# A change to a kernel

A Trainium2 kernel in raw Bass. Each change is traced through the code before it is run; then its result is given, and at the end why.

## The inputs

From the reference program:

~~~python
kernel_name = 'mk_cond_seq_d2_seqx_r4_d7c5d6'
~~~

The reference program's inputs, by name, type and shape:

~~~text
x: float32 [64, 64, 512]
itok_B_17_1546: int32 [64]
itok_B_1_2: int32 [64]
_lenS: int32 [64]
L0_cond_Wq: float32 [512, 512]
L0_cond_Wk: float32 [512, 512]
L0_cond_Wv: float32 [512, 512]
L0_cond_Wp: float32 [512, 512]
L0_cond_bp: float32 [512]
L0_cond_cW1: float32 [512, 2048]
L0_cond_cb1: float32 [2048]
L0_cond_cW2: float32 [2048, 512]
L0_cond_cb2: float32 [512]
L0_cond_mW1: float32 [1024, 2048]
L0_cond_mb1: float32 [2048]
L0_cond_mW2: float32 [2048, 512]
L0_cond_mb2: float32 [512]
L1_cond_W_down: float32 [3, 512, 256]
L1_cond_b_down: float32 [3, 256]
L1_cond_W_up: float32 [3, 256, 512]
L1_cond_b_up: float32 [3, 512]
L1_cond_gamma: float32 [3, 512]
L1_cond_beta: float32 [3, 512]
~~~

## The kernel

This version passes the check below. Parts that the changes do not touch are left out, as marked.

~~~python
from contextlib import ExitStack
import concourse.bass as bass
from concourse import mybir
P = 128
F32 = mybir.dt.float32
F32R = mybir.dt.float32r
I32 = mybir.dt.int32
ALU = mybir.AluOpType
ACT = mybir.ActivationFunctionType
AX_X = mybir.AxisListType.X
B, S, D = 64, 64, 512
H = 4 * D
R, KD = 3, 256
TOK = 512
NT = B * S // TOK
BT = TOK // S
DC = D // P
JH = H // P
NP = TOK // P
SCALE = float(D) ** -0.5
# ... lines 21 to 23 left out
QT, QA, QC, QM = DC, DC, JH, 2 * JH
# ... lines 25 to 28 left out
LATE = B - BT
NG = 2 * R
NPAIR = B // 2 + 2 * ((R - 1) // 2)
NSLOT = 2 * NPAIR
UNROLL = 4
LOOPS = (NPAIR - 3) // UNROLL
CB1, MB1, BP, CB2, MB2 = 0, JH, 2 * JH, 2 * JH + DC, 2 * JH + 2 * DC
NBIAS = 2 * JH + 3 * DC
def program(nc, xT, xk, w1c, w1m, w2c, w2m, wqT, wkT, wvT, wp, bias, target, role,
            wd, wu, bd, bu, gamma, beta, out):
    wa_dram = nc.dram_tensor("wa_blocks", (2 * DC, P, D), F32).ap()
    z_dram = nc.dram_tensor("z_by_batch", (B, P, DC * S), F32).ap()
    ctx = ExitStack()
    with ctx:
        def sb(name, shape, dt=F32, on=ctx):
# ... lines 44 to 49 stand in the diff
        ident = sb("ident", [P, P])
        ident_r = sb("ident_r", [P, P], F32R)
        iota_p = sb("iota_p", [P, DC])
        iota_f = sb("iota_f", [P, NSLOT])
        ohb = sb("ohb", [P, DC, B])
        first_t = sb("first_t", [1, NPAIR], I32)
        second_t = sb("second_t", [1, NPAIR], I32)
        role_t = sb("role_t", [1, NPAIR], I32)
        brow = sb("brow", [2, R, KD + D], F32R)
        mhalf = sb("mhalf", [P, 1])
        ones2f = sb("ones2f", [2, P])
# ... lines 61 to 74 stand in the diff
        h_hi, h_lo = hl("h", [P, 2, TOK], main)
        w2_hi, w2_lo = hl("w2", [P, W2_RING, D], main)
        w2_st = sb("w2_st", [P, W2_RING, D], on=main)
        w1_st = sb("w1_st", [P, W1_STAGE, D], on=main)
        w1_hi, w1_lo = hl("w1", [P, W1_RING, D], main)
        a_hi, a_lo = hl("a", [P, DC, TOK], main)
        c_hi, c_lo = hl("c", [P, DC, TOK], main)
        xr = sb("xr", [P, DC, TOK], on=main)
        zb = sb("zb", [P, BT, DC, S], on=main)
        hf = sb("hf", [P, 2, TOK], on=main)
        mx = sb("mx", [P, 1], on=main)
        nmx = sb("nmx", [P, 1], on=main)
        rs = sb("rs", [P, 1], on=main)
# ... lines 88 to 114 stand in the diff
        wu_hi, wu_lo = hl("wu", [P, R, KD // P, D])
        with ExitStack() as staging:
            l1_st = sb("l1_st", [P, R, DC * KD], on=staging)
        z_hi, z_lo = hl("z", [P, 4, DC, P])
        zs = sb("zs", [P, 4, 2, DC, S])
# ... lines 120 to 134 left out
        def bank(name):
            return ctx.enter_context(nc.psum_tensor(name, [P, 512], F32))
        hb = [bank("hb0"), bank("hb1")]
# ... lines 138 to 145 stand in the diff
        w1_loaded = [sem(f"w1_loaded{k}") for k in range(W1_STAGE)]
        w2_loaded = [sem(f"w2_loaded{k}") for k in range(W2_RING)]
        w1_hi_s, w1_lo_s = sem("w1_hi_split"), sem("w1_lo_split")
        w2_hi_s, w2_lo_s = sem("w2_hi_split"), sem("w2_lo_split")
# ... lines 150 to 162 stand in the diff
        const_in, const_s, pool_c = sem("constants_loaded"), sem("dve_constants"), sem("pool_constants")
        ohb_s, zero_p = sem("onehot_bias"), sem("p_exp_zeroed")
        qk_loaded = [sem(f"wq_wk_loaded{k}") for k in range(DC)]
        wv_loaded, wp_loaded = sem("wv_loaded"), sem("wp_loaded")
        qw_hi, qw_lo = sem("projection_hi"), sem("projection_lo")
        wa_mm, wa_out, wa_stored = sem("product_mm"), sem("product_out"), sem("product_stored")
        sort_in, sort_v, sort_mm, sorted_s = sem("roles_loaded"), sem("sort_vector"), sem("sort_mm"), sem("order_ready")
        l1_loaded, l1_hi, l1_lo = [sem("down_loaded"), sem("up_loaded")], sem("adapter_hi"), sem("adapter_lo")
        rows_loaded = sem("bias_rows_loaded")
        row_hi, row_lo, row_in = sem("bias_row_hi"), sem("bias_row_lo"), sem("bias_row_moved")
        gb_loaded, ones_s, mhalf_s = sem("gamma_beta_loaded"), sem("ones_ready"), sem("minus_half")
        zl = [sem(f"z_loaded{k}") for k in range(4)]
        zh_s, zl_s = sem("z_hi_split"), sem("z_lo_split")
        d_mm, gelu_s, ht_mm, ht_hi_s, ht_lo_s = sem("down_mm"), sem("gelu_done"), sem("ht_mm"), sem("ht_hi_ready"), sem("ht_lo_ready")
        u_mm, st_s, mv_s, ve_s = sem("up_mm"), sem("stats"), sem("mean_var"), sem("var_eps")
        rstd_s, nb_s, yn_s, yg_s, yo_s = sem("rstd"), sem("neg_mean_rstd"), sem("normalised"), sem("times_gamma"), sem("row_ready")
# ... lines 179 to 204 stand in the diff
            sp.wait_ge(wa_stored, 32)
            def load_w1(q, k, src, reuse=True):
# ... lines 207 to 284 left out
            for m in range(sp_loops * UNROLL, NPAIR):
                unit(m, m % 4, m + 6 < NPAIR)
            for s in range(2):
                uses = (NPAIR + 1 - s) // 2
                sp.wait_ge(b_stored[s], 16 * uses)
# ... lines 290 to 295 stand in the diff
            pool.wait_ge(pool_c, 2)
            pool.wait_ge(mhalf_s, 1)
            nc.gpsimd.affine_select(out=ident[:], in_=ident[:], compare_op=ALU.not_equal, fill=1.0,
                                    base=0, pattern=[[-1, P]], channel_multiplier=1).then_inc(pool_c, 1)
            nc.gpsimd.affine_select(out=before[:], in_=before[:], compare_op=ALU.is_gt, fill=0.0,
                                    base=0, pattern=[[1, B]], channel_multiplier=-1).then_inc(pool_c, 1)
            nc.gpsimd.iota(iota_p[:], pattern=[[P, DC]], base=0, channel_multiplier=1,
                           allow_small_or_imprecise_dtypes=True).then_inc(pool_c, 1)
            nc.gpsimd.iota(iota_f[:], pattern=[[1, NSLOT]], base=0, channel_multiplier=0,
                           allow_small_or_imprecise_dtypes=True).then_inc(pool_c, 1)
            nc.gpsimd.iota(even[:], pattern=[[2, B // 2]], base=0, channel_multiplier=0,
                           allow_small_or_imprecise_dtypes=True).then_inc(pool_c, 1)
# ... lines 308 to 322 stand in the diff
                    pool.wait_ge(xk_lo_s, i * NP + (NP + p - 1))
                    load_xk(i + 1, p)
                pool.wait_ge(x_lo_s, i * DC + 2 * DC)
                nxt = (i + 2) % NT
                pool.dma_start(x_st[:], xT[bass.ds(nxt, 1)].rearrange("o p c n -> (o p) c n")).then_inc(x_loaded, 16)
# ... lines 328 to 331 left out
                pool.dma_start(xr[:], xT[bass.ds(i + 1, 1)].rearrange("o p c n -> (o p) c n")).then_inc(xr_loaded, 16)
            pool.wait_ge(x_lo_s, (NT + 1) * DC)
            pool.dma_start(l1_st[:], wd.rearrange("p r k n -> p r (k n)")).then_inc(l1_loaded[0], 16)
            pool.wait_ge(l1_lo, R)
# ... lines 336 to 363 left out
            store_first(NPAIR - 1, (NPAIR - 1) % 2)
            for s in range(2):
                pool.wait_ge(a_stored[s], 16 * ((NPAIR + 1 - s) // 2))
        @block.scalar
# ... lines 368 to 377 stand in the diff
                else:
                    act.wait_ge(w1_loaded[k % W1_STAGE], (q - 2 * DC - k % W1_STAGE) * (16 // W1_STAGE) + 16)
                nc.scalar.copy(w1_hi[:, k % W1_RING, :], w1_st[:, k % W1_STAGE, :]).then_inc(w1_hi_s, 1)
            def split_w2(n, k):
                act.wait_ge(w2_loaded[k % W2_RING], (n - k % W2_RING) * (16 // W2_RING) + 16)
# ... lines 383 to 416 stand in the diff
                    nc.scalar.activation(a_hi[:, c, :], hb[c % 2][:], ACT.Identity,
                                         bias=bcol(BP + c)).then_inc(h_hi_s, 1)
                    split_w1(q + c + W1_AHEAD, pos + c + W1_AHEAD)
            def gelu(g, j, col):
# ... lines 421 to 423 left out
                nc.scalar.activation(hf[:, j % 2, :], hb[j % 2][:], ACT.Gelu,
                                     bias=bcol(col + j)).then_inc(h_hi_s, 1)
            def stage_c(g, q, pos, n, x_next):
                for j in range(JH):
                    split_w1(q + j + W1_AHEAD, pos + j + W1_AHEAD)
                    gelu(g, j, CB1)
                    split_w2(n + j + 1, j + 1)
                    if 4 <= j < 4 + DC:
                        split_x(x_next, j - 4)
# ... lines 433 to 446 left out
            def split_l1(j):
                for load, w, j0 in ((0, wd_hi, 4), (1, wu_hi, 10)):
                    if j0 <= j < j0 + R:
                        act.wait_ge(l1_loaded[load], 16)
                        nc.scalar.copy(w[:, j - j0].rearrange("p k n -> p (k n)"), l1_st[:, j - j0, :]).then_inc(l1_hi, 1)
            def split_z(n, slot):
                if isinstance(n, int) and n < 2:
                    act.wait_ge(l1_lo, 2 * R)
                act.wait_ge(zl[slot], (n - slot) * 8 + 32)
                nc.scalar.copy(z_hi[:, slot].rearrange("p c (k s) -> p c k s", k=2),
                               zs[:, slot].rearrange("p k c s -> p c k s")).then_inc(zh_s, 1)
            def cms_hi(t):
                for c in range(DC):
                    act.wait_ge(cf_s, t * DC + c + 1)
# ... lines 461 to 480 stand in the diff
                split_w1(QT + QA + j + W1_AHEAD, j + W1_AHEAD)
                gelu(2 * DC, j, CB1)
                if j == 0:
                    act.wait_ge(w2_loaded[1], 16)
                    nc.scalar.copy(w2_hi[:, 1, :], w2_st[:, 1, :]).then_inc(w2_hi_s, 1)
# ... lines 486 to 506 left out
            def gelu_pair(n, slot):
                act.wait_ge(d_mm, n + 1)
                nc.scalar.activation(hs[:, slot, :], d_ps[slot][:, 0:KD], ACT.Gelu).then_inc(gelu_s, 1)
            def normalise(n, slot):
                act.wait_ge(nb_s, n + 1)
                nc.scalar.activation(yn[:, slot, :], u_ps[slot][:], ACT.Identity, bias=nbias[:, slot:slot + 1],
                                     scale=rstd[:, slot:slot + 1]).then_inc(yn_s, 1)
# ... lines 514 to 522 stand in the diff
                        act.wait_ge(u_mm, n)
                    split_z(n + 3, (u + 3) % 4)
            gelu_pair(0, 0)
# ... lines 526 to 535 left out
        def _(dve):
            nc.vector.memset(pe_[:], 0.0).then_inc(zero_p, 1)
            nc.vector.memset(ones[:], 1.0).then_inc(const_s, 1)
            dve.wait_ge(pool_c, 7)
            nc.vector.tensor_copy(ident_r[:], ident[:]).then_inc(const_s, 1)
# ... lines 541 to 557 stand in the diff
                    dve.wait_ge(w1_lo_s, DC)
# ... lines 559 to 587 stand in the diff
                    link(nc.vector.tensor_scalar(flags[:], even[:], y_bank[0:B, NG + r:NG + r + 1], None, ALU.is_lt))
                    link(nc.vector.reduce_sum(half[:, r:r + 1], flags[:], AX_X))
                link(nc.vector.memset(start[:, 0:1], 0.0))
                for r in range(1, NG):
                    link(nc.vector.scalar_tensor_tensor(out=start[:, r:r + 1], in0=half[:, r - 1:r], scalar=2.0,
# ... lines 593 to 597 left out
            def sort_pairs():
# ... lines 599 to 606 left out
                nc.vector.tensor_copy(first_t[:], pick[:, 0]).then_inc(sorted_s, 1)
                nc.vector.tensor_copy(role_t[:], pick[:, 1]).then_inc(sorted_s, 1)
                nc.vector.tensor_copy(second_t[:], pick[:, 2]).then_inc(sorted_s, 1)
            def split_w1(q, k):
                dve.wait_ge(w1_hi_s, q + 1)
                nc.vector.tensor_tensor(w1_lo[:, k % W1_RING, :], w1_st[:, k % W1_STAGE, :],
                                        f32(w1_hi[:, k % W1_RING, :]), ALU.subtract).then_inc(w1_lo_s, 1)
            def split_w2(n, k):
                dve.wait_ge(w2_hi_s, n + 1)
                nc.vector.tensor_tensor(w2_lo[:, k % W2_RING, :], w2_st[:, k % W2_RING, :],
                                        f32(w2_hi[:, k % W2_RING, :]), ALU.subtract).then_inc(w2_lo_s, 1)
            def split_x(t, c):
# ... lines 619 to 631 stand in the diff
                nc.vector.reciprocal(rinv[:], rs[:]).then_inc(rinv_s, 1)
                dve.wait_ge(rinv_s, m + 1)
                nc.vector.tensor_scalar(pn[:], pe_[:], rinv[:], None, ALU.mult).then_inc(pn_s, 1)
            def split_xk(m, p):
# ... lines 636 to 659 stand in the diff
                                        ALU.subtract).then_inc(h_lo_s, 1)
            def stage_a(g, q, pos, between=None):
                for c in range(DC):
                    dve.wait_ge(h_hi_s, g + c + 1)
                    nc.vector.scalar_tensor_tensor(out=a_lo[:, c, :], in0=hb[c % 2][:], scalar=bcol(BP + c),
                                                   in1=f32(a_hi[:, c, :]), op0=ALU.add,
                                                   op1=ALU.subtract).then_inc(h_lo_s, 1)
# ... lines 667 to 675 left out
            def stage_c(g, q, pos, n, x_next, more={}):
                for j in range(JH):
                    split_w1(q + j + W1_AHEAD, pos + j + W1_AHEAD)
                    h_lo_half(g, j)
                    split_w2(n + j + 1, j + 1)
                    if 4 <= j < 4 + DC:
                        split_x(x_next, j - 4)
                    if j in more:
                        more[j]()
# ... lines 685 to 723 left out
            def add_x(t, c):
                dve.wait_ge(cf_s, t * DC + c + 1)
                dve.wait_ge(xr_loaded, t * 16 + 16)
                nc.vector.tensor_tensor(xr[:, c, :], xr[:, c, :], cf[:, c, :], ALU.add).then_inc(xr_sum, 1)
            def cms_lo(t, c):
                dve.wait_ge(c_hi_s, t * DC + c + 1)
                nc.vector.tensor_tensor(c_lo[:, c, :], cf[:, c, :], f32(c_hi[:, c, :]),
                                        ALU.subtract).then_inc(c_lo_s, 1)
            def z_chunk(t, c, n_end):
# ... lines 733 to 735 left out
                nc.vector.scalar_tensor_tensor(out=zt[:, c % 2, :], in0=acc[c][:], scalar=bcol(MB2 + c),
                                               in1=xr[:, c, :], op0=ALU.add, op1=ALU.add).then_inc(zt_s, 1)
                dve.wait_ge(zt_s, t * DC + c + 1)
                nc.vector.tensor_scalar(zb[:, :, c, :], batches(zt[:, c % 2, :]), 0.0, 1.0,
# ... lines 740 to 759 stand in the diff
                q = i * Q_ITER + Q_PRE
                n = i * (2 * JH) + JH
                t_lo_half(g, 0)
                split_w1(q + W1_AHEAD, W1_AHEAD)
# ... lines 764 to 847 left out
        def _(pe):
            def mm3(ps, w, x, first, last):
                nc.tensor.matmul(ps, w[0], x[0], start=first, stop=False)
                nc.tensor.matmul(ps, w[0], x[1], start=False, stop=False)
                return nc.tensor.matmul(ps, w[1], x[0], start=False, stop=last)
            def chunk(pair, k, cols):
                return [half[:, k, cols] for half in pair]
            ALL = slice(0, TOK)
            def w1_block(k, c):
                cols = slice(c * P, (c + 1) * P)
# ... lines 858 to 870 stand in the diff
                nc.tensor.matmul(y_bank[0:B, 0:NG], before[:], onehot[:], start=True, stop=True).then_inc(sort_mm, 1)
                nc.tensor.matmul(y_bank[0:B, NG:2 * NG], ones[:], onehot[:], start=True, stop=True).then_inc(sort_mm, 1)
            def sort_gather():
                pe.wait_ge(sort_v, 8 + 2 * NG + 1 + (NG - 1) + 4)
                for v in range(3):
                    ins = nc.tensor.matmul(y_bank[0:1, 64 + v * NSLOT:64 + (v + 1) * NSLOT], batch_f[:, v:v + 1],
                                           slot1[:], start=True, stop=True)
                ins.then_inc(sort_mm, 1)
            def project(g, c, w, x, first=None):
# ... lines 880 to 883 left out
                for k in range(DC):
                    ins = mm3(hb[c % 2][:], w1_block(w + c, k), chunk(x, k, ALL), k == 0, k == DC - 1)
                ins.then_inc(h_mm, 1)
            def half_step(pos, bank, kq, x, first, last, ready=None):
                for k in range(DC):
                    if ready is not None and k in (0, DC - 1):
                        pe.wait_ge(h_lo_s, ready - (k == 0))
                    ins = mm3(hb[bank][:], w1_block(pos + kq, k), chunk(x, k, ALL), first and k == 0, last and k == DC - 1)
                if last:
                    ins.then_inc(h_mm, 1)
            def second_layer(g_next, j, free=None):
                pe.wait_ge(h_lo_s, g_next)
                if free is not None:
                    pe.wait_ge(*free)
                for c in range(DC):
                    cols = slice(c * P, (c + 1) * P)
# ... lines 900 to 926 stand in the diff
                    if j:
                        second_layer(g + j, j - 1, free if j == 1 else None)
                    if j in more:
                        more[j]()
            def stage_m(g, pos, t, pair, flush=None):
# ... lines 932 to 936 left out
                half_step(pos, 1, 2, (a_hi, a_lo), True, False)
# ... lines 938 to 965 stand in the diff
            with pe.Fori(0, NT - 1) as i:
                g = i * G_ITER + G_PRE
                pe.wait_ge(x_lo_s, i * DC + 2 * DC)
                project(g, 0, 0, (x_hi, x_lo))
                second_layer(g, JH - 1)
                for c in range(1, DC):
# ... lines 972 to 978 stand in the diff
                    project(ga, c, QT + QM, (y_hi, y_lo))
                stage_c(ga + DC, (zt_s, i * DC + DC))
            g = (NT - 1) * G_ITER + G_PRE
            stage_m(g, 0, NT - 1, None, flush=lambda: second_layer(g, JH - 1))
# ... lines 983 to 989 stand in the diff
                return ap[:, bass.ds(r, 1)].rearrange("p o n -> p (o n)")
            def down(n, u):
# ... lines 992 to 995 left out
                for k in range(DC):
                    w = [rows(half[:, :, k, :], r) for half in (wd_hi, wd_lo)]
                    ins = mm3(ps, (z_hi[:, u % 4, k, :], z_lo[:, u % 4, k, :]), w, False, k == DC - 1)
                ins.then_inc(d_mm, 1)
            def turn(n, u, reuse):
                r = pair_role(n)
                pe.wait_ge(gelu_s, n + 1)
                for k in range(KD // P):
                    ins = nc.tensor.transpose(ht_ps[u % 2][:, k * P:(k + 1) * P], hs[:, u % 2, k * P:(k + 1) * P],
# ... lines 1005 to 1017 left out
            def up(n, u, r):
                pe.wait_ge(ht_lo_s, n + 1)
                for k in range(KD // P):
                    w = [rows(half[:, :, k, :], r) for half in (wu_hi, wu_lo)]
                    cols = slice(k * P, (k + 1) * P)
                    ins = mm3(u_ps[u % 2][:], (ht_hi[:, u % 2, cols], ht_lo[:, u % 2, cols]), w, False,
# ... lines 1024 to 1038 left out
def kernel(**inputs):
# ... lines 1040 to 1043 left out
    def rows(w):
# ... lines 1045 to 1077 left out
~~~

## The check

Each version is built for the chip and then run in the instruction-level simulator with its race detector on. The run must end, and the outputs must be finite and agree with the reference within bounds. A version can fail by a data race, a semaphore race, a deadlock, NaN or inf, wrong values, a read of memory that it has not written, or a refusal by the build. The simulator fills memory that was never written with NaN and refuses most reads of bytes that still belong to an earlier tile. The race detector takes semaphore waits and drains, with what follows from them, as order. Queue order serves between TensorE's matmuls and transposes, except in the row-tile case below; on another engine it does not order a compute instruction's write after an earlier compute instruction's read, whatever the distance. It also counts as data races, when nothing orders them, two engines on one PSUM bank and 32-partition quadrant, reads included; two matmuls from different row tiles of one tiling mode into one bank and quadrant; and two Pool instructions in which different Q7 cores both read or both write the same 16 partitions, the cores being counted from each operand's start partition. A wait on an engine's compute instruction covers its earlier compute instructions. Most reads of SBUF or PSUM bytes last written under another tensor's name are refused, padding included.

## Change 1, to the kernel above

~~~diff
--- before.py
+++ after.py
@@ -44,6 +44,8 @@
             return on.enter_context(nc.sbuf_tensor(name, shape, dt))
         def sem(name):
             return ctx.enter_context(nc.semaphore(name))
+        def f32(ap):
+            return ap.bitcast(F32)
         def hl(name, shape, on=ctx):
             return sb(name + "_hi", shape, F32R, on), sb(name + "_lo", shape, F32R, on)
         bias_sb = sb("bias_sb", [P, NBIAS])
@@ -61,14 +63,34 @@
         ones2 = sb("ones2", [2, P], F32R)
         early = ExitStack()
         x_st = sb("x_st", [P, DC, TOK], on=early)
-        x_hi, x_lo = hl("x", [P, DC, TOK], early)
+        x_hl = sb("x_hi_lo", [P, 2, DC, TOK], F32R, early)
+        x_hi, x_lo = x_hl[:, 0], x_hl[:, 1]
         xk_st = sb("xk_st", [P, 2, D], on=early)
         xk_hi, xk_lo = hl("xk", [P, D], early)
         t_hi, t_lo = hl("t", [P, DC, TOK], early)
         y_hi, y_lo = hl("y", [P, DC, TOK], early)
-        with ExitStack() as rows_made:
-            brow_f = sb("brow_f", [1, R, KD + D], on=rows_made)
-            brow_lo = sb("brow_lo", [1, R, KD + D], F32R, rows_made)
+        with ExitStack() as tile0:
+            role_i = sb("role_i", [B, 1], I32, tile0)
+            role_f = sb("role_f", [B, 1], on=tile0)
+            batch_f = sb("batch_f", [B, 3], on=tile0)
+            group_f = sb("group_f", [B, 1], on=tile0)
+            onehot = sb("onehot", [B, NG], on=tile0)
+            before = sb("before", [B, B], on=tile0)
+            ones = sb("ones", [B, B], on=tile0)
+            even = sb("even", [B, B // 2], on=tile0)
+            flags = sb("flags", [B, B // 2], on=tile0)
+            half = sb("half", [B, NG], on=tile0)
+            start = sb("start", [B, NG], on=tile0)
+            rank_r = sb("rank_r", [B, NG], on=tile0)
+            rank = sb("rank", [B, 1], on=tile0)
+            slot1 = sb("slot1", [B, NSLOT], on=tile0)
+            slots = sb("slots", [1, 3, NPAIR, 2], on=tile0)
+            empty = sb("empty", [1, NPAIR, 2], on=tile0)
+            fill = sb("fill", [1, 3, NPAIR], on=tile0)
+            pick = sb("pick", [1, 3, NPAIR], on=tile0)
+            rows_f = sb("rows_f", [R, KD + D], on=tile0)
+            rows_hi, rows_lo = hl("rows", [R, KD + D], tile0)
+            wv_st = sb("wv_st", [P, DC, D], on=tile0)
         main = ExitStack()
         cf = sb("cf", [P, DC, TOK], on=main)
         zt = sb("zt", [P, 2, TOK], on=main)
@@ -88,27 +110,11 @@
         rinv = sb("rinv", [P, 1], on=main)
         pe_ = sb("p_exp", [P, P], on=main)
         pn = sb("p_norm", [P, P], on=main)
-        pt_hi, pt_lo = hl("pt", [P, P], main)
+        s_sb = sb("s_sb", [P, S], on=main)
+        y_sb = sb("y_sb", [P, DC, P], on=main)
+        pt_hl = sb("pt_hi_lo", [P, 2, P], F32R, main)
         tgt_i = sb("tgt_i", [P, B], I32, main)
         tgt_f = sb("tgt_f", [P, B], on=main)
-        role_i = sb("role_i", [B, 1], I32, main)
-        role_f = sb("role_f", [B, 1], on=main)
-        batch_f = sb("batch_f", [B, 3], on=main)
-        group_f = sb("group_f", [B, 1], on=main)
-        onehot = sb("onehot", [B, NG], on=main)
-        before = sb("before", [B, B], on=main)
-        ones = sb("ones", [B, B], on=main)
-        even = sb("even", [B, B // 2], on=main)
-        flags = sb("flags", [B, B // 2], on=main)
-        half = sb("half", [B, NG], on=main)
-        start = sb("start", [B, NG], on=main)
-        rank_r = sb("rank_r", [B, NG], on=main)
-        rank = sb("rank", [B, 1], on=main)
-        slot1 = sb("slot1", [B, NSLOT], on=main)
-        slots = sb("slots", [1, 3, NPAIR, 2], on=main)
-        empty = sb("empty", [1, NPAIR, 2], on=main)
-        fill = sb("fill", [1, 3, NPAIR], on=main)
-        pick = sb("pick", [1, 3, NPAIR], on=main)
         main.close()
         early.close()
         wd_hi, wd_lo = hl("wd", [P, R, DC, KD])
@@ -138,8 +144,16 @@
         acc = [bank(f"acc{c}") for c in range(DC)]
         sp_bank = bank("scores")
         y_bank = bank("yb")
-        s_ps = sp_bank[:, 0:P]
-        pt_ps = sp_bank[:, P:2 * P]
+        def s_parts(bank):
+            return bank[:, 0:2 * P].rearrange("p (h n) -> p h n", h=2)
+        def pt_part(bank):
+            return bank[:, 2 * P:3 * P]
+        def y_parts(bank):
+            return bank[:].rearrange("p (c h n) -> p c h n", c=2, h=2)
+        s_banks = [sp_bank]
+        y_banks = [y_bank, y_bank]
+        s_banks0 = [sp_bank, hb[1]]
+        y_banks0 = [y_bank, hb[0]]
         d_ps = hb
         ht_ps = [sp_bank, y_bank]
         u_ps = acc
@@ -150,13 +164,14 @@
         h_mm = sem("h_mm")
         h_hi_s, h_lo_s = sem("h_hi_ready"), sem("h_lo_ready")
         acc_mm = sem("acc_mm")
+        x0_loaded = sem("x_of_tile0_loaded")
         x_loaded, x_hi_s, x_lo_s = sem("x_loaded"), sem("x_hi_split"), sem("x_lo_split")
         xk_loaded = [sem("xk_loaded0"), sem("xk_loaded1")]
         xk_hi_s, xk_lo_s = sem("xk_hi_split"), sem("xk_lo_split")
-        s_mm, mx_s, nmx_s, exp_s = sem("scores_mm"), sem("row_max"), sem("neg_max"), sem("exp_done")
+        s_mm, s_sum, mx_s, nmx_s, exp_s = sem("scores_mm"), sem("scores_summed"), sem("row_max"), sem("neg_max"), sem("exp_done")
         rinv_s, pn_s = sem("row_inverse"), sem("p_normalised")
         pt_mm, pt_hi_s, pt_lo_s = sem("pt_mm"), sem("pt_hi_ready"), sem("pt_lo_ready")
-        y_mm, y_hi_s, y_lo_s = sem("y_mm"), sem("y_hi_ready"), sem("y_lo_ready")
+        y_mm, y_sum, y_hi_s, y_lo_s = sem("y_mm"), sem("y_summed"), sem("y_hi_ready"), sem("y_lo_ready")
         cf_s, c_hi_s, c_lo_s = sem("cms_f32"), sem("cms_hi_ready"), sem("cms_lo_ready")
         xr_loaded, xr_sum = sem("xr_loaded"), sem("xr_summed")
         zt_s, z_ready, z_stored = sem("z_unclipped"), sem("z_ready"), sem("z_stored")
@@ -179,26 +194,24 @@
         a_stored = [sem("first_stored0"), sem("first_stored1")]
         b_stored = [sem("second_stored0"), sem("second_stored1")]
         zb_rows = zb[:].rearrange("p b c s -> p (b c s)").rearrange("p (k n) -> p k n", k=DC)
-        def f32(ap):
-            return ap.bitcast(F32)
         def bcol(col):
             return bias_sb[:, col:col + 1]
         block = ctx.enter_context(nc.Block())
         @block.sync
         def _(sp):
             for k in range(DC):
-                sp.dma_start(x_st[:, k, :], wqT[:, k, :]).then_inc(qk_loaded[k], 16)
+                sp.dma_start(xr[:, k, :], wqT[:, k, :]).then_inc(qk_loaded[k], 16)
                 sp.dma_start(zb_rows[:, k, :], wkT[:, k, :]).then_inc(qk_loaded[k], 16)
-            sp.dma_start(brow_f[:, :, 0:KD], bd).then_inc(rows_loaded, 16)
-            sp.dma_start(brow_f[:, :, KD:KD + D], bu).then_inc(rows_loaded, 16)
+            sp.dma_start(x_st[:], xT[0]).then_inc(x0_loaded, 16)
+            sp.dma_start(wv_st[:], wvT).then_inc(wv_loaded, 16)
             sp.dma_start(role_i[:], role).then_inc(sort_in, 16)
             sp.dma_start(bias_sb[:], bias).then_inc(const_in, 16)
             sp.dma_start(tgt_i[:], target.to_broadcast([P, B])).then_inc(const_in, 16)
-            sp.dma_start(xr[:], wvT).then_inc(wv_loaded, 16)
             sp.wait_ge(qw_lo, 2 * DC)
             sp.dma_start(zb_rows, wp).then_inc(wp_loaded, 16)
-            sp.wait_ge(row_lo, 1)
-            sp.dma_start(f32(brow[1:2]), f32(brow_lo[:])).then_inc(row_in, 16)
+            for r in range(R):
+                sp.dma_start(f32(brow[0:1, r, :]), f32(rows_hi[r:r + 1, :])).then_inc(row_in, 16)
+                sp.dma_start(f32(brow[1:2, r, :]), f32(rows_lo[r:r + 1, :])).then_inc(row_in, 16)
             for k in range(2):
                 sp.wait_ge(wa_out, DC * (k + 1))
                 sp.dma_start(wa_dram[k * DC:(k + 1) * DC].rearrange("j p n -> p j n"), w1_st[:]).then_inc(wa_stored, 16)
@@ -290,6 +303,8 @@
                 sp.wait_ge(a_stored[s], 16 * uses)
         @block.gpsimd
         def _(pool):
+            pool.dma_start(rows_f[:, 0:KD], bd).then_inc(rows_loaded, 16)
+            pool.dma_start(rows_f[:, KD:KD + D], bu).then_inc(rows_loaded, 16)
             nc.gpsimd.memset(ident[:], 0.0).then_inc(pool_c, 1)
             nc.gpsimd.memset(before[:], 1.0).then_inc(pool_c, 1)
             nc.gpsimd.memset(mhalf[:], -0.5).then_inc(mhalf_s, 1)
@@ -308,15 +323,12 @@
             def load_xk(t, p):
                 pool.dma_start(xk_st[:, p % 2, :], xk[bass.ds(t * NP + p, 1)].rearrange("o p d -> (o p) d")
                                ).then_inc(xk_loaded[p % 2], 16)
-            pool.wait_ge(qw_lo, 2 * DC)
-            pool.dma_start(x_st[:], xT[0]).then_inc(x_loaded, 16)
-            pool.wait_ge(qw_lo, 2 * DC + 1)
-            pool.dma_start(xr[:], xT[0]).then_inc(xr_loaded, 16)
+            pool.wait_ge(x0_loaded, 16)
             for p in range(NP):
                 if p >= 2:
                     pool.wait_ge(xk_lo_s, p - 1)
                 pool.dma_start(xk_st[:, p % 2, :], xk[p]).then_inc(xk_loaded[p % 2], 16)
-            pool.wait_ge(x_lo_s, DC)
+            pool.dma_start(xr[:], xT[0]).then_inc(xr_loaded, 16)
             pool.dma_start(x_st[:], xT[1]).then_inc(x_loaded, 16)
             with pool.Fori(0, NT - 1) as i:
                 for p in range(NP):
@@ -368,10 +380,8 @@
         def _(act):
             for k in range(DC):
                 act.wait_ge(qk_loaded[k], 32)
-                nc.scalar.copy(t_hi[:, k, :], x_st[:, k, :]).then_inc(qw_hi, 1)
+                nc.scalar.copy(t_hi[:, k, :], xr[:, k, :]).then_inc(qw_hi, 1)
                 nc.scalar.copy(y_hi[:, k, :], zb_rows[:, k, :]).then_inc(qw_hi, 1)
-            act.wait_ge(wv_loaded, 16)
-            nc.scalar.copy(a_hi[:], xr[:]).then_inc(qw_hi, 1)
             def split_w1(q, k):
                 if isinstance(q, int) and q < 2 * DC:
                     act.wait_ge(wa_out, DC if q < DC else 2 * DC)
@@ -383,34 +393,37 @@
                 act.wait_ge(acc_mm, n - 1)
                 nc.scalar.copy(w2_hi[:, k % W2_RING, :], w2_st[:, k % W2_RING, :]).then_inc(w2_hi_s, 1)
             def split_x(t, c):
-                act.wait_ge(x_loaded, t * 16 + 16)
+                if isinstance(t, int) and t == 0:
+                    act.wait_ge(x0_loaded, 16)
+                else:
+                    act.wait_ge(x_loaded, t * 16)
                 nc.scalar.copy(x_hi[:, c, :], x_st[:, c, :]).then_inc(x_hi_s, 1)
             def softmax(m):
                 act.wait_ge(nmx_s, m + 1)
                 for k in range(2):
                     r = slice(k * S, (k + 1) * S)
-                    ins = nc.scalar.activation(pe_[r, r], s_ps[r, r], ACT.Exp, bias=nmx[r, :], scale=SCALE,
+                    ins = nc.scalar.activation(pe_[r, r], s_sb[r, :], ACT.Exp, bias=nmx[r, :], scale=SCALE,
                                                accum_out=rs[r, :])
                 ins.then_inc(exp_s, 1)
             def split_xk(m, p):
                 act.wait_ge(xk_loaded[p % 2], (m - p % 2) * 8 + 16)
                 nc.scalar.copy(xk_hi[:], xk_st[:, p % 2, :]).then_inc(xk_hi_s, 1)
-            def split_pt(m):
+            def split_pt(m, bank):
                 act.wait_ge(pt_mm, m + 1)
-                nc.scalar.copy(pt_hi[:], pt_ps).then_inc(pt_hi_s, 1)
-            def split_y(m, p):
-                act.wait_ge(y_mm, m + 1)
-                nc.scalar.copy(y_hi[:, :, p * P:(p + 1) * P],
-                               y_bank[:].rearrange("p (c n) -> p c n", c=DC)).then_inc(y_hi_s, 1)
+                nc.scalar.copy(pt_hl[:, 0], pt_part(bank)).then_inc(pt_hi_s, 1)
+            def split_y(m, p, h):
+                act.wait_ge(y_sum, m * 2 + h + 1)
+                nc.scalar.copy(y_hi[:, 2 * h:2 * h + 2, p * P:(p + 1) * P], y_sb[:, 2 * h:2 * h + 2]).then_inc(y_hi_s, 1)
             def attention(m, s):
                 p = s // 4
                 if s % 4 == 0:
                     softmax(m + p)
                 if s % 4 == 1:
-                    split_pt(m + p)
+                    split_pt(m + p, sp_bank)
                     split_xk(m + p, p)
                 if s % 4 == 2:
-                    split_y(m + p, p)
+                    split_y(m + p, p, 0)
+                    split_y(m + p, p, 1)
             def stage_a(g, q, pos):
                 for c in range(DC):
                     act.wait_ge(h_mm, g + c + 1)
@@ -461,20 +474,32 @@
                     nc.scalar.copy(c_hi[:, c, :], cf[:, c, :]).then_inc(c_hi_s, 1)
             for c in range(DC):
                 split_x(0, c)
-            act.wait_ge(wp_loaded, 16)
-            nc.scalar.copy(c_hi[:], zb_rows).then_inc(qw_hi, 1)
             for k in range(DC):
                 split_w1(k, k)
-            act.wait_ge(zero_p, 1)
+            act.wait_ge(wv_loaded, 16)
             for c in range(DC):
                 act.wait_ge(h_mm, c + 1)
                 nc.scalar.copy(t_hi[:, c, :], hb[c % 2][:]).then_inc(h_hi_s, 1)
-            for s in range(JH):
-                attention(0, s)
-            for k in range(DC):
+                if c == 0:
+                    act.wait_ge(wp_loaded, 16)
+                nc.scalar.copy(a_hi[:, c, :], wv_st[:, c, :]).then_inc(qw_hi, 1)
+                nc.scalar.copy(c_hi[:, c, :], zb_rows[:, c, :]).then_inc(qw_hi, 1)
+            act.wait_ge(zero_p, 1)
+            softmax(0)
+            for p in range(NP):
+                split_pt(p, s_banks0[p % 2])
+                split_xk(p, p)
+                if p + 1 < NP:
+                    softmax(p + 1)
+                else:
+                    for k in range(2):
+                        split_w1(DC + k, DC + k)
+                split_y(p, p, 0)
+                split_y(p, p, 1)
+            for k in range(2, DC):
                 split_w1(DC + k, DC + k)
             stage_a(DC, QT, QT)
-            act.wait_ge(row_in, 16)
+            act.wait_ge(row_in, 2 * R * 16)
             act.wait_ge(w2_loaded[0], 16)
             nc.scalar.copy(w2_hi[:, 0, :], w2_st[:, 0, :]).then_inc(w2_hi_s, 1)
             for j in range(JH):
@@ -514,9 +539,12 @@
             def unit(n, u, z, d, norm):
                 act.wait_ge(ht_mm, n + 1)
                 nc.scalar.copy(ht_hi[:, u % 2, :], ht_ps[u % 2][:, 0:KD]).then_inc(ht_hi_s, 1)
+                early = isinstance(n, int) and n == 1
+                if early:
+                    gelu_pair(n + 1, (u + 1) % 2)
                 if norm:
                     normalise(n - 1, (u - 1) % 2)
-                if d:
+                if d and not early:
                     gelu_pair(n + 1, (u + 1) % 2)
                 if z:
                     if norm:
@@ -541,17 +569,16 @@
             def split_projection(n, lo, hi, src):
                 dve.wait_ge(qw_hi, n + 1)
                 nc.vector.tensor_tensor(lo, src, f32(hi), ALU.subtract).then_inc(qw_lo, 1)
-            for k in range(DC):
-                split_projection(2 * k, t_lo[:, k, :], t_hi[:, k, :], x_st[:, k, :])
-                split_projection(2 * k + 1, y_lo[:, k, :], y_hi[:, k, :], zb_rows[:, k, :])
             nc.vector.memset(ones2f[:], 1.0).then_inc(ones_s, 1)
             dve.wait_ge(ones_s, 1)
             nc.vector.tensor_copy(ones2[:], ones2f[:]).then_inc(ones_s, 1)
             dve.wait_ge(rows_loaded, 32)
-            nc.vector.tensor_copy(brow[0:1], brow_f[:]).then_inc(row_hi, 1)
+            nc.vector.tensor_copy(rows_hi[:], rows_f[:]).then_inc(row_hi, 1)
             dve.wait_ge(row_hi, 1)
-            nc.vector.tensor_tensor(brow_lo[:], brow_f[:], f32(brow[0:1]), ALU.subtract).then_inc(row_lo, 1)
-            split_projection(2 * DC, a_lo[:], a_hi[:], xr[:])
+            nc.vector.tensor_tensor(rows_lo[:], rows_f[:], f32(rows_hi[:]), ALU.subtract).then_inc(row_lo, 1)
+            for k in range(DC):
+                split_projection(2 * k, t_lo[:, k, :], t_hi[:, k, :], xr[:, k, :])
+                split_projection(2 * k + 1, y_lo[:, k, :], y_hi[:, k, :], zb_rows[:, k, :])
             def product(m):
                 dve.wait_ge(wa_mm, m + 1)
                 if m == DC:
@@ -559,29 +586,29 @@
                     dve.wait_ge(wa_stored, 16)
                 k = m % DC
                 nc.vector.tensor_copy(w1_st[:, :, k * P:(k + 1) * P],
-                                      hb[m % 2][:].rearrange("p (j n) -> p j n", j=DC)).then_inc(wa_out, 1)
-            for m in range(DC):
-                product(m)
-            dve.wait_ge(const_in, 32)
-            nc.vector.tensor_copy(tgt_f[:], tgt_i[:]).then_inc(const_s, 1)
-            dve.wait_ge(const_s, 3)
-            for c in range(DC):
-                nc.vector.tensor_scalar(ohb[:, c, :], tgt_f[:], iota_p[:, c:c + 1], bcol(CB2 + c),
-                                        ALU.is_equal, ALU.add).then_inc(ohb_s, 1)
+                                      acc[k][:].rearrange("p (j n) -> p j n", j=DC)).then_inc(wa_out, 1)
+            def onehot_bias():
+                dve.wait_ge(const_in, 32)
+                nc.vector.tensor_copy(tgt_f[:], tgt_i[:]).then_inc(const_s, 1)
+                dve.wait_ge(const_s, 3)
+                for c in range(DC):
+                    nc.vector.tensor_scalar(ohb[:, c, :], tgt_f[:], iota_p[:, c:c + 1], bcol(CB2 + c),
+                                            ALU.is_equal, ALU.add).then_inc(ohb_s, 1)
             did = [0]
             def link(ins):
                 did[0] += 1
                 ins.then_inc(sort_v, 1)
                 dve.wait_ge(sort_v, did[0])
-            dve.wait_ge(sort_in, 16)
-            link(nc.vector.tensor_copy(role_f[:], role_i[:]))
-            link(nc.vector.tensor_scalar(role_f[:], role_f[:], 0.0, float(R - 1), ALU.max, ALU.min))
-            link(nc.vector.tensor_copy(batch_f[:, 0:1], iota_p[0:B, 0:1]))
-            link(nc.vector.memset(batch_f[:, 1:2], 1.0))
-            link(nc.vector.tensor_copy(batch_f[:, 2:3], role_f[:]))
-            link(nc.vector.tensor_scalar(group_f[:], batch_f[:, 0:1], float(LATE), float(R), ALU.is_ge, ALU.mult))
-            link(nc.vector.tensor_tensor(group_f[:], group_f[:], role_f[:], ALU.add))
-            link(nc.vector.tensor_scalar(onehot[:], iota_f[0:B, 0:NG], group_f[:], None, ALU.is_equal))
+            def sort_groups():
+                dve.wait_ge(sort_in, 16)
+                link(nc.vector.tensor_copy(role_f[:], role_i[:]))
+                link(nc.vector.tensor_scalar(role_f[:], role_f[:], 0.0, float(R - 1), ALU.max, ALU.min))
+                link(nc.vector.tensor_copy(batch_f[:, 0:1], iota_p[0:B, 0:1]))
+                link(nc.vector.memset(batch_f[:, 1:2], 1.0))
+                link(nc.vector.tensor_copy(batch_f[:, 2:3], role_f[:]))
+                link(nc.vector.tensor_scalar(group_f[:], batch_f[:, 0:1], float(LATE), float(R), ALU.is_ge, ALU.mult))
+                link(nc.vector.tensor_tensor(group_f[:], group_f[:], role_f[:], ALU.add))
+                link(nc.vector.tensor_scalar(onehot[:], iota_f[0:B, 0:NG], group_f[:], None, ALU.is_equal))
             def sort_slots():
                 dve.wait_ge(sort_mm, 2)
                 for r in range(NG):
@@ -619,13 +646,16 @@
                 dve.wait_ge(x_hi_s, t * DC + c + 1)
                 nc.vector.tensor_tensor(x_lo[:, c, :], x_st[:, c, :], f32(x_hi[:, c, :]),
                                         ALU.subtract).then_inc(x_lo_s, 1)
-            def row_max(m):
+            def row_max(m, bank):
                 dve.wait_ge(s_mm, m + 1)
+                parts = s_parts(bank).rearrange("p h n -> p n h")
                 for k in range(2):
                     r = slice(k * S, (k + 1) * S)
-                    ins = nc.vector.reduce_max(mx[r, :], s_ps[r, r], AX_X)
-                    ins.then_inc(mx_s, 1)
-                dve.wait_ge(mx_s, m * 2 + 2)
+                    ins = nc.vector.reduce_sum(s_sb[r, :], parts[r, r, :], AX_X)
+                ins.then_inc(s_sum, 1)
+                dve.wait_ge(s_sum, m + 1)
+                nc.vector.reduce_max(mx[:], s_sb[:], AX_X).then_inc(mx_s, 1)
+                dve.wait_ge(mx_s, m + 1)
                 nc.vector.tensor_scalar(nmx[:], mx[:], -SCALE, None, ALU.mult).then_inc(nmx_s, 1)
             def normalise_p(m):
                 dve.wait_ge(exp_s, m + 1)
@@ -636,24 +666,26 @@
                 dve.wait_ge(xk_hi_s, m + 1)
                 nc.vector.tensor_tensor(xk_lo[:], xk_st[:, p % 2, :], f32(xk_hi[:]),
                                         ALU.subtract).then_inc(xk_lo_s, 1)
-            def split_pt(m):
+            def split_pt(m, bank):
                 dve.wait_ge(pt_hi_s, m + 1)
-                nc.vector.tensor_tensor(pt_lo[:], pt_ps, f32(pt_hi[:]), ALU.subtract).then_inc(pt_lo_s, 1)
-            def split_y(m, p):
-                dve.wait_ge(y_hi_s, m + 1)
-                cols = slice(p * P, (p + 1) * P)
-                nc.vector.tensor_tensor(y_lo[:, :, cols], y_bank[:].rearrange("p (c n) -> p c n", c=DC),
-                                        f32(y_hi[:, :, cols]), ALU.subtract).then_inc(y_lo_s, 1)
+                nc.vector.tensor_tensor(pt_hl[:, 1], pt_part(bank), f32(pt_hl[:, 0]), ALU.subtract).then_inc(pt_lo_s, 1)
+            def split_y(m, p, h, bank):
+                dve.wait_ge(y_mm, m * 2 + h + 1)
+                nc.vector.reduce_sum(y_sb[:, 2 * h:2 * h + 2], y_parts(bank).rearrange("p c h n -> p c n h"), AX_X).then_inc(y_sum, 1)
+                dve.wait_ge(y_hi_s, m * 2 + h + 1)
+                half = (slice(None), slice(2 * h, 2 * h + 2), slice(p * P, (p + 1) * P))
+                nc.vector.tensor_tensor(y_lo[half], y_sb[:, 2 * h:2 * h + 2], f32(y_hi[half]), ALU.subtract).then_inc(y_lo_s, 1)
             def attention(m, s):
                 p = s // 4
                 if s % 4 == 0:
-                    row_max(m + p)
+                    row_max(m + p, sp_bank)
                     normalise_p(m + p)
                 if s % 4 == 1:
-                    split_pt(m + p)
+                    split_pt(m + p, sp_bank)
                     split_xk(m + p, p)
                 if s % 4 == 2:
-                    split_y(m + p, p)
+                    for h in range(2):
+                        split_y(m + p, p, h, y_banks[h])
             def t_lo_half(g, c):
                 dve.wait_ge(h_hi_s, g + c + 1)
                 nc.vector.tensor_tensor(t_lo[:, c, :], hb[c % 2][:], f32(t_hi[:, c, :]),
@@ -740,20 +772,36 @@
                                         ALU.max, ALU.min).then_inc(z_ready, 1)
             for c in range(DC):
                 split_x(0, c)
-            split_projection(2 * DC + 1, c_lo[:], c_hi[:], zb_rows)
+            for m in range(DC):
+                product(m)
             for k in range(DC):
                 split_w1(k, k)
             for c in range(DC):
                 t_lo_half(0, c)
-            for s in range(JH):
-                attention(0, s)
-                if s % 4 == 0:
-                    product(DC + s // 4)
-            for k in range(DC):
+                split_projection(2 * DC + 2 * c, a_lo[:, c, :], a_hi[:, c, :], wv_st[:, c, :])
+                split_projection(2 * DC + 2 * c + 1, c_lo[:, c, :], c_hi[:, c, :], zb_rows[:, c, :])
+            row_max(0, s_banks0[0])
+            normalise_p(0)
+            product(DC)
+            for p in range(NP):
+                split_pt(p, s_banks0[p % 2])
+                split_xk(p, p)
+                if p + 1 < NP:
+                    row_max(p + 1, s_banks0[(p + 1) % 2])
+                    normalise_p(p + 1)
+                    product(DC + p + 1)
+                else:
+                    for k in range(2):
+                        split_w1(DC + k, DC + k)
+                for h in range(2):
+                    split_y(p, p, h, y_banks0[h])
+                if p == 1:
+                    sort_groups()
+            for k in range(2, DC):
                 split_w1(DC + k, DC + k)
             stage_a(DC, QT, QT)
             split_w2(0, 0)
-            stage_c(2 * DC, QT + QA, 0, 0, 1, {6: sort_slots, 12: sort_pairs})
+            stage_c(2 * DC, QT + QA, 0, 0, 1, {2: onehot_bias, 6: sort_slots, 12: sort_pairs})
             dve.wait_ge(ohb_s, DC)
             with dve.Fori(0, NT - 1) as i:
                 g = i * G_ITER + G_PRE
@@ -858,13 +906,13 @@
                 return w1_hi[:, k % W1_RING, cols], w1_lo[:, k % W1_RING, cols]
             def product(m):
                 lhs, rhs = ((t_hi, t_lo), (y_hi, y_lo)) if m < DC else ((a_hi, a_lo), (c_hi, c_lo))
-                if m >= 2:
-                    pe.wait_ge(wa_out, m - 1)
                 rows = slice((m % DC) * P, (m % DC + 1) * P)
+                if m == DC:
+                    pe.wait_ge(wa_out, DC)
                 for k in range(DC):
                     if m % DC == 0:
-                        pe.wait_ge(qw_lo, 2 * k + 2 if m < DC else 2 * DC + 2)
-                    ins = mm3(hb[m % 2][:], chunk(lhs, k, rows), chunk(rhs, k, ALL), k == 0, k == DC - 1)
+                        pe.wait_ge(qw_lo, m // DC * 2 * DC + 2 * k + 2)
+                    ins = mm3(acc[m % DC][:], chunk(lhs, k, rows), chunk(rhs, k, ALL), k == 0, k == DC - 1)
                 ins.then_inc(wa_mm, 1)
             def sort_counts():
                 pe.wait_ge(sort_v, 8)
@@ -900,27 +948,47 @@
                     ins = mm3(acc[c][:], (w2_hi[:, j % W2_RING, cols], w2_lo[:, j % W2_RING, cols]),
                               (h_hi[:, j % 2, :], h_lo[:, j % 2, :]), j == 0, j == JH - 1)
                 ins.then_inc(acc_mm, 1)
-            def scores(m, p):
+            def scores(m, p, bank):
                 cols = slice(p * P, (p + 1) * P)
+                wide = s_parts(bank)
+                rest = wide[:, 1]
                 for k in range(DC):
-                    ins = mm3(s_ps, chunk((t_hi, t_lo), k, cols), chunk((x_hi, x_lo), k, cols), k == 0, k == DC - 1)
+                    if k:
+                        nc.tensor.matmul(rest, t_lo[:, k, cols], x_hi[:, k, cols], start=False, stop=False)
+                    ins = nc.tensor.matmul(wide, t_hi[:, k, cols], x_hl[:, :, k, cols], start=k == 0,
+                                           stop=k == DC - 1)
+                    if k == 0:
+                        nc.tensor.matmul(rest, t_lo[:, k, cols], x_hi[:, k, cols], start=False, stop=False)
                 ins.then_inc(s_mm, 1)
-            def attention(m, s):
+            def turn_p(m, bank):
+                pe.wait_ge(pn_s, m + 1)
+                nc.tensor.transpose(pt_part(bank), pn[:], ident[:]).then_inc(pt_mm, 1)
+            def values(m, h, bank):
+                if h == 0:
+                    pe.wait_ge(pt_lo_s, m + 1)
+                    pe.wait_ge(xk_lo_s, m + 1)
+                    if not isinstance(m, int) or m:
+                        pe.wait_ge(y_lo_s, m * 2)
+                elif bank is y_bank:
+                    pe.wait_ge(y_sum, m * 2 + 1)
+                wide = y_parts(bank)
+                for c in range(2):
+                    cols = slice((2 * h + c) * P, (2 * h + c + 1) * P)
+                    nc.tensor.matmul(wide[:, c], xk_hi[:, cols], pt_hl[:], start=True, stop=False)
+                    ins = nc.tensor.matmul(wide[:, c, 1], xk_lo[:, cols], pt_hl[:, 0], start=False, stop=True)
+                ins.then_inc(y_mm, 1)
+            def attention(m, s, before_second_layer):
                 p = s // 4
+                if before_second_layer:
+                    if s % 4 == 2:
+                        values(m + p, 0, y_banks[0])
+                    return
                 if s % 4 == 0:
-                    scores(m + p, p)
+                    scores(m + p, p, sp_bank)
                 if s % 4 == 1:
-                    pe.wait_ge(pn_s, m + p + 1)
-                    nc.tensor.transpose(pt_ps, pn[:], ident[:]).then_inc(pt_mm, 1)
+                    turn_p(m + p, sp_bank)
                 if s % 4 == 2:
-                    pe.wait_ge(pt_lo_s, m + p + 1)
-                    pe.wait_ge(xk_lo_s, m + p + 1)
-                    if not isinstance(m, int) or m + p:
-                        pe.wait_ge(y_lo_s, m + p)
-                    for c in range(DC):
-                        cols = slice(c * P, (c + 1) * P)
-                        ins = mm3(y_bank[:, cols], (xk_hi[:, cols], xk_lo[:, cols]), (pt_hi[:], pt_lo[:]), True, True)
-                    ins.then_inc(y_mm, 1)
+                    values(m + p, 1, y_banks[1])
             def stage_c(g, free, more={}):
                 for j in range(JH):
                     half_step(0, j % 2, j, (a_hi, a_lo), True, True, g if j == 0 else None)
@@ -938,28 +1006,35 @@
                 pe.wait_ge(c_lo_s, t * DC + DC)
                 half_step(pos, 0, 1, (c_hi, c_lo), False, True)
                 if pair is not None:
-                    attention(pair, 0)
+                    attention(pair, 0, False)
                 half_step(pos, 1, 3, (c_hi, c_lo), False, True)
                 second_layer(g + 1, 0, (cf_s, t * DC + DC))
                 if pair is not None:
-                    attention(pair, 1)
+                    attention(pair, 1, False)
                 for j in range(2, JH):
                     half_step(pos, j % 2, 2 * j, (a_hi, a_lo), True, False)
                     half_step(pos, j % 2, 2 * j + 1, (c_hi, c_lo), False, True)
+                    if pair is not None:
+                        attention(pair, j, True)
                     second_layer(g + j, j - 1)
                     if pair is not None:
-                        attention(pair, j)
+                        attention(pair, j, False)
             for m in range(DC):
                 product(m)
             pe.wait_ge(x_lo_s, DC)
             for c in range(DC):
                 project(0, c, 0, (x_hi, x_lo), first=c + 1 if c < 2 else None)
             pe.wait_ge(h_lo_s, DC)
-            for s in range(JH):
-                attention(0, s)
-                if s % 4 == 0:
-                    product(DC + s // 4)
-            pe.wait_ge(y_lo_s, NP)
+            scores(0, 0, s_banks0[0])
+            product(DC)
+            for p in range(NP):
+                turn_p(p, s_banks0[p % 2])
+                if p + 1 < NP:
+                    scores(p + 1, p + 1, s_banks0[(p + 1) % 2])
+                    product(DC + p + 1)
+                for h in range(2):
+                    values(p, h, y_banks0[h])
+            pe.wait_ge(y_lo_s, 2 * NP)
             for c in range(DC):
                 project(DC, c, QT, (y_hi, y_lo), first=QT + c + 1 if c < 2 else None)
             stage_c(2 * DC, None, {4: sort_counts, 10: sort_gather})
@@ -972,7 +1047,7 @@
                     project(g, c, 0, (x_hi, x_lo))
                 stage_m(g + DC, QT, i, i * NP + NP)
                 ga = g + DC + JH
-                pe.wait_ge(y_lo_s, i * NP + 2 * NP)
+                pe.wait_ge(y_lo_s, i * (2 * NP) + 4 * NP)
                 project(ga, 0, QT + QM, (y_hi, y_lo))
                 second_layer(ga, JH - 1)
                 for c in range(1, DC):
@@ -983,7 +1058,7 @@
             second_layer(g + JH, JH - 1)
             pe.wait_ge(l1_lo, 2 * R)
             pe.wait_ge(ones_s, 2)
-            pe.wait_ge(row_in, 16)
+            pe.wait_ge(row_in, 2 * R * 16)
             def pair_role(n):
                 return pe.value_load(role_t[0:1, bass.ds(n, 1)], min_val=0, max_val=R - 1)
             def rows(ap, r):
~~~

### Trace

1. Hunks in order.
- `f32` moves up.
- `x_hl` [P,2,DC,TOK] replaces `x_hi`/`x_lo`. A new scope `tile0` holds the sort tiles, `rows_f`, `rows_hi`, `rows_lo` and `wv_st`; it closes before `main`, so these alias `cf`, `zt`, `h_*`.
- `s_sb`, `y_sb`, `pt_hl` join `main`.
- Helpers `s_parts`, `pt_part`, `y_parts`; tile 0 also uses `hb[1]` and `hb[0]`.
- New semaphores `x0_loaded`, `s_sum`, `y_sum`.
- SP: `wqT` goes to `xr`, `xT[0]` to `x_st`, `wvT` to `wv_st`; six DMAs into `brow` on `row_in`; `sp.wait_ge(row_lo, 1)` is removed.
- Pool: loads `rows_f`; the waits on `qw_lo` and `x_lo_s` give way to `x0_loaded`.
- ACT: new counts in `split_x`, `split_y`; tile 0 is reordered; `row_in` rises to 96; early `gelu_pair` for n = 1.
- DVE: rows split moves ahead of the projection splits; `product` reads `acc[k]`; `onehot_bias` and `sort_groups` move; reductions into `s_sb`, `y_sb`.
- PE: `product` writes `acc`; new `scores`, `turn_p`, `values`; `y_lo_s` counts double.

2. Is the removed `row_lo` wait replaced? The `brow` DMAs follow `sp.wait_ge(qw_lo, 2 * DC)`. On DVE the write of `rows_lo` now stands before the eight `split_projection` calls, and a wait on an engine's compute instruction covers its earlier compute instructions. `qw_lo` at 8 therefore covers `rows_hi` and `rows_lo`. Six DMAs give 96 = `2 * R * 16`, the value ACT and PE wait for.

3. Is `pool.dma_start(xr[:], xT[0])` ordered after the readers of `wqT` in `xr`? Those readers are the ACT copies into `t_hi` and the DVE `split_projection(2 * k, ...)`. The Pool loop waits for `xk_lo_s` at 1 (p = 2) and 2 (p = 3). DVE raises `xk_lo_s` in `split_xk`, after its projection splits, and after a wait on `xk_hi_s`, which ACT raises after its copies. Both readers are covered.

4. Is `pool.dma_start(x_st[:], xT[1])` safe without `x_lo_s`? The same `xk_lo_s` value of 2 follows DVE `split_x(0, c)` in program order, and ACT's `split_x(0, c)` precedes its `split_xk`. Counts: `x_loaded` is 16 after tile 1, and `split_x(1, c)` waits `1 * 16`. Loop trip i = 0 loads tile 2 (32) after `x_lo_s` reaches 8; `split_x(2)` waits 32. Trip i = 6 loads `nxt` = 0, total 128, matching t = 8.

5. Do the splits into `a_hi`, `c_hi` count right? After 8 early increments, ACT raises `qw_hi` to 9 + 2c and 10 + 2c; DVE waits `n + 1` with n = 8 + 2c and 9 + 2c. PE `product(4)` waits `qw_lo` at 8 + 2k + 2 = 10, 12, 14, 16. `wv_loaded` and `wp_loaded` are waited before the first reads. `t_hi` is overwritten after `h_mm`, which follows `product(0..3)` on PE.

6. `product` into `acc`: m = 4 waits `wa_out` at 4, so all four reads of `acc[0..3]` are complete before m = 4..7 write them. On DVE, `product(0..3)` now comes after `split_x(0, c)`; ACT's `split_x` needs only `x0_loaded`, so no cycle forms.

7. Scores accumulation. k = 0: `wide` (columns 0:256) with `start=True`, then `rest` adds on 128:256. The Trainium skill, page "PSUM — Partial Sum Buffer", states that a first matmul clears the written-bits of the bank but not the data, and that later matmuls add where the bit is set. For k = 1..3 all columns 0:256 have bits set and add. In `values`, c = 1 starts at columns 256:512 after c = 0 has finished, so the cleared bits harm nothing. The sum over `h` gives hi·hi + hi·lo + lo·hi in both places.

8. Score banks in tile 0. p = 0: `turn_p(0, sp_bank)` waits `pn_s` 1, after DVE's read in `row_max(0)`. `scores(1)` writes `hb[1]`, free since `pe.wait_ge(h_lo_s, DC)`. p = 1: `turn_p(1, hb[1])` waits `pn_s` 2; `scores(2)` writes `sp_bank`, last read by `split_pt(0)`, covered by `pt_lo_s` 1 in `values(0, 0)`. p = 2: `scores(3)` writes `hb[1]` after `pt_lo_s` 2. ACT and DVE reads of `pt_part` are ordered by `pt_hi_s`. No conflict remains here.

9. Value banks. `values(p, 0)` writes `y_bank` after `y_lo_s` reaches 2p, which covers both reductions of pair p − 1. `values(p, 1)` writes `hb[0]` behind the same wait. In the main loop both halves use `y_bank`, and h = 1 waits `y_sum` at 2m + 1. The wait `y_lo_s` at `2 * NP` = 8 frees `hb[0]` for `project(DC, ...)`; in the loop 8i + 16 matches 8 per tile. `sort_counts` writes `y_bank` later than that wait.

10. Write after read on SBUF tiles. `s_sb` is rewritten by `row_max(p + 1)` after `normalise_p(p)` waited on `exp_s`. `y_sb[:, 2h:2h+2]` is rewritten after `y_mm`, which follows PE's wait on `y_lo_s` 2m, covering DVE's own earlier read. `pt_hl[:, 0]` is written after `pt_mm` p + 1, which follows `values(p − 1)` on PE; DVE's earlier read is covered by `pt_lo_s`. `xk_hi` is written after that same `pt_mm` wait. `mx` is rewritten after `exp_s`, which follows `nmx_s`.

11. Is there a cycle in the new interleave? At p = 0 DVE's `row_max(1)` needs `scores(1)`, issued before `values(0, 0)`; ACT's `softmax(1)` needs `nmx_s` 2, which DVE raises before `split_y(0)`. DVE `product(4)` needs `wa_stored` 16 and `w1_lo_s` 4, both available earlier. At p = 3 ACT's `split_w1(4)` waits `wa_out` 8, raised at p = 2. Every wait has a producer ahead of it.

12. Aliasing under `tile0`. Per partition the sort tiles take about 2 × the 1 to 3 KiB range, roughly 4.6 KiB; the three row tiles 9 KiB; `wv_st` 8 KiB, in all about 21.6 KiB. They cover `cf` (8 KiB), `zt` (4 KiB), `h_hi`, `h_lo` (4 KiB each) and about 1.6 KiB of `w2_hi`. The sort tiles sit under `cf`, and `sort_pairs` at j = 12 precedes the writes of `cf` on DVE; those lines are left out. ACT's first write of `w2_hi[:, 0]` follows `stage_a`, whose `h_mm` waits follow the PE waits on `qw_lo` 16, covering the reads of `wv_st`. The `h_*` writes over `rows_lo` follow `act.wait_ge(row_in, 96)`, and DVE's follow `h_hi_s`. The SP loads into `w2_st` lie past 24 KiB if `W2_RING` is at least 2, which `w2_loaded[1]` implies.

13. Moved DVE blocks. `sort_groups` reads `iota_p`, `iota_f` after `pool_c` 7 and keeps eight links. `onehot_bias` at j = 2 precedes `dve.wait_ge(ohb_s, DC)`; `bias_sb` is read by `stage_a` earlier. `const_in` is now waited on DVE only at j = 2, so the reads `bcol(BP + c)` on ACT and DVE need another order. SP waits on no `const_in` in the printed lines; before the change DVE's early `dve.wait_ge(const_in, 32)` ordered both engines. The DMA of `bias_sb` increments only `const_in`, and the Trainium skill, page "DMA: Bandwidth & Descriptors", states that completion is not first-in first-out per issuing engine. The printed `stage_a` on ACT waits only `h_mm` before its bias read at c = 0; the omitted lines (667 to 675 on DVE, the SP body) are unchanged and are not shown to hold such a wait.

14. Space grows by about 2 KiB in `main`; the total cannot be formed. The early `gelu_pair` needs `d_mm` 3 before `yn_s` 1; the PE lines that decide this are left out.

15. Weighing. Steps 2 to 12 close. Step 13 leaves the DMA write of `bias_sb` unordered against the bias read in ACT's `stage_a` at c = 0, because the only printed wait on `const_in` moved behind it. The detector should report that pair on every schedule, before the adapter phase is reached. A data race is forecast.

Verdict before the run: it fails with a data race (chance of passing: 14 in 100).

### Result

The version passed the check.

## Why change 1 passed

A near version failed with a data race:

~~~text
RaceCondition: Single-core race (core 0)
WRITE(y_sb) without proper synchronization with prior op READ(y_sb) which is DVE instruction #57, but this WRITE is only synchronized with DVE instructions through #56.
Prior Instruction I-2947 : DVE TensorTensor wait:S[y_hi_ready]>=1 out=[dt.float32r@y_lo_set:[[2048, 128], [512, 2], [1, 128]]] in=[dt.float32@y_sb_set:[[256, 128], [1, 256]], dt.float32@y_hi_set:[[2048, 128], [512, 2], [1, 128]]] op=AluOpType.subtract  update:S[y_lo_ready]++1
[cut]
~~~

From that version to this one (the hunks that bear on the fault; 7 others are left out):

~~~diff
--- before.py
+++ after.py
@@ -112,5 +112,5 @@
         pn = sb("p_norm", [P, P], on=main)
         s_sb = sb("s_sb", [P, S], on=main)
-        y_sb = sb("y_sb", [P, 2, P], on=main)
+        y_sb = sb("y_sb", [P, DC, P], on=main)
         pt_hl = sb("pt_hi_lo", [P, 2, P], F32R, main)
         tgt_i = sb("tgt_i", [P, B], I32, main)
@@ -410,5 +414,5 @@
             def split_y(m, p, h):
                 act.wait_ge(y_sum, m * 2 + h + 1)
-                nc.scalar.copy(y_hi[:, 2 * h:2 * h + 2, p * P:(p + 1) * P], y_sb[:]).then_inc(y_hi_s, 1)
+                nc.scalar.copy(y_hi[:, 2 * h:2 * h + 2, p * P:(p + 1) * P], y_sb[:, 2 * h:2 * h + 2]).then_inc(y_hi_s, 1)
             def attention(m, s):
                 p = s // 4
@@ -667,8 +672,8 @@
             def split_y(m, p, h, bank):
                 dve.wait_ge(y_mm, m * 2 + h + 1)
-                nc.vector.reduce_sum(y_sb[:], y_parts(bank).rearrange("p c h n -> p c n h"), AX_X).then_inc(y_sum, 1)
+                nc.vector.reduce_sum(y_sb[:, 2 * h:2 * h + 2], y_parts(bank).rearrange("p c h n -> p c n h"), AX_X).then_inc(y_sum, 1)
                 dve.wait_ge(y_hi_s, m * 2 + h + 1)
                 half = (slice(None), slice(2 * h, 2 * h + 2), slice(p * P, (p + 1) * P))
-                nc.vector.tensor_tensor(y_lo[half], y_sb[:], f32(y_hi[half]), ALU.subtract).then_inc(y_lo_s, 1)
+                nc.vector.tensor_tensor(y_lo[half], y_sb[:, 2 * h:2 * h + 2], f32(y_hi[half]), ALU.subtract).then_inc(y_lo_s, 1)
             def attention(m, s):
                 p = s // 4
~~~

The tightest new spot is `y_sb`. In the near version it is `[P, 2, P]`, shared by both halves. The message names DVE's `y_lo` subtraction for pair 0, h = 0 (`y_hi_ready` ≥ 1) as the read. The write is likely the `reduce_sum` for h = 1, which waits only for `y_mm`. By the check's rule, queue order on DVE does not order a write after an earlier read. This version gives each half `y_sb[:, 2 * h:2 * h + 2]`. The next write of a half follows `y_mm`, which follows `pe.wait_ge(y_lo_s, m * 2)` and so both earlier reads.

The other risk is the reading of `bias_sb` in `stage_a`, ahead of the moved wait on `const_in`. SP issues the `bias_sb` load before `sp.dma_start(zb_rows, wp)`, and ACT passes `act.wait_ge(wp_loaded, 16)` before `stage_a`; DVE follows through `h_hi_s`. This likely closes the pair; no message confirms it. The Trainium skill, "DMA: Bandwidth & Descriptors", says each DMA engine's increment lands after its earlier writes. That would carry this order for a 128-partition load on 16 engines, though the page still advises waiting on the first DMA's own semaphore. On the chip: not run.

The trace in hindsight. Step 13 went wrong: "the reads `bcol(BP + c)` on ACT and DVE need another order", after which it searched only for waits on `const_in`. It assumed a later SP DMA covers nothing. The page's warning concerns a later DMA on one engine, whereas `zb_rows` spans 128 partitions. The printed `act.wait_ge(wp_loaded, 16)`, noted in step 5, was never tested for what it covers of the earlier SP load of `bias_sb`. Step 15 then forecast the race on every schedule and left 14 in 100 for a pass.

Step 12 miscounted. The sort tiles sum to 3068 bytes before padding, not 4.6 KiB, and `tile0` to 20476 bytes against 20480 for `cf`, `zt`, `h_hi`, `h_lo`. So `rows_lo` lies mostly under `zt`, and `wv_st` mostly, not wholly, under `h_*`. Step 14 is also wrong: `main` gains 2304 bytes and loses 3068. Step 10 closed `y_sb` correctly.

To carry over. When a wait on a DMA's semaphore moves later than a reader, check whether that reader already waits on a later, full-width DMA from the same queue before calling it a race. When one DVE scratch tile serves two consecutive steps, look for a semaphore between the read and the next write.
